# Ordering of the SP queue's broadcast of the row maxima into the shared `decay` buffer against the previous pair's output normalisation

A Trainium2 kernel in raw Bass, reviewed for correctness before it was run.

## The reference

~~~python
import numpy as np
import jax
import jax.numpy as jnp
def _softmax(x, axis=-1):
    return jax.nn.softmax(x, axis=axis)
def _gelu(x):
    return jax.nn.gelu(x, approximate=True)
def _silu(x):
    return jax.nn.silu(x)
def _sigmoid(x):
    return jax.nn.sigmoid(x)
def _layernorm(x, axis=-1, eps=1e-05):
    m = jnp.mean(x, axis=axis, keepdims=True)
    v = jnp.var(x, axis=axis, keepdims=True)
    return (x - m) / jnp.sqrt(v + eps)
def _scatter_add(tgt, idx, src, axis=0):
    return tgt.at[idx].add(src)
def _segment_sum(src, seg, n):
    return jax.ops.segment_sum(src, seg, n)
kernel_name = 'mk_xattn_ffn_d1_seqx_r4_3c2c3c'
def setup_inputs(seed: int=0):
    np.random.seed(seed)
    _w = jnp.asarray
    def _rec_inputs():
        import jax
        import jax.numpy as jnp
        _rk = jax.random.key(seed)
        x = -0.0002928 + 1 * jax.random.normal(jax.random.fold_in(_rk, 1), (16, 256, 256), jnp.float32)
        _lenS = 256 - jax.random.randint(jax.random.fold_in(_rk, 7), (16,), 0, max(1, 256 // 4) + 1, jnp.int32)
        _lenS2 = 256 - jax.random.randint(jax.random.fold_in(_rk, 8), (16,), 0, max(1, 256 // 4) + 1, jnp.int32)
        _ctx_1024P = jax.random.normal(jax.random.fold_in(_rk, 11), (16, 16, 256), jnp.float32)
        _ctx_1024c = jax.random.dirichlet(jax.random.fold_in(_rk, 511), 0.3 * jnp.ones((16,), jnp.float32), (16, 256))
        _ctx_1024t = jnp.einsum('bsk,bkd->bsd', _ctx_1024c, _ctx_1024P)
        _ctx_1024t = _ctx_1024t * jax.lax.rsqrt(jnp.mean(jnp.square(_ctx_1024t)) + 1e-12) * 0.953939
        ctx_1024 = -1.39393e-06 + 0.999914 * (_ctx_1024t + 0.3 * jax.random.normal(jax.random.fold_in(_rk, 611), (16, 256, 256), jnp.float32))
        return (x, ctx_1024)
    x, ctx_1024 = _rec_inputs()
    def _L0_xattn_setup():
        import jax, jax.numpy as jnp
        import numpy as np
        B, S, DIM, NH = (2, 512, 256, 8)
        DH = DIM // NH
        GATE_SOFT_CAP = 15.0
        BACKEND_EPS = 5e-05
        NORM_EPS = 1e-06
        def _mlstm_parallel(q, k, v, i_pre, f_pre):
            log_fg = jax.nn.log_sigmoid(f_pre)
            lf_cs = jnp.cumsum(log_fg, axis=-1)
            lf = jnp.concatenate([jnp.zeros_like(lf_cs[..., :1]), lf_cs], axis=-1)
            log_d = lf[..., 1:, None] - lf[..., None, 1:] + i_pre[..., None, :]
            t_idx = jnp.arange(q.shape[2])
            mask = t_idx[:, None] >= t_idx[None, :]
            log_d = jnp.where(mask, log_d, -jnp.inf)
            m = jnp.max(log_d, axis=-1, keepdims=True)
            d_mat = jnp.exp(log_d - m)
            scores = jnp.einsum('bhtd,bhsd->bhts', q, k) * (1.0 / np.sqrt(DH))
            s_mat = scores * d_mat
            denom = jnp.maximum(jnp.abs(jnp.sum(s_mat, axis=-1, keepdims=True)), jnp.exp(-m)) + BACKEND_EPS
            return jnp.einsum('bhts,bhsd->bhtd', s_mat, v) / denom
        key = jax.random.key(seed)
        kq, kk, kv, kw = jax.random.split(key, 4)
        q = jax.random.normal(kq, (B, S, DIM), dtype=jnp.float32)
        k = jax.random.normal(kk, (B, S, DIM), dtype=jnp.float32)
        v = jax.random.normal(kv, (B, S, DIM), dtype=jnp.float32)
        ifgate_w = 0.02 * jax.random.normal(kw, (2 * NH, 3 * DIM), dtype=jnp.float32)
        ifgate_b = jnp.concatenate([jnp.full((NH,), -10.0, dtype=jnp.float32), jnp.linspace(3.0, 6.0, NH, dtype=jnp.float32)])
        outnorm_w = jnp.zeros((DIM,), dtype=jnp.float32)
        return {'q': q, 'k': k, 'v': v, 'ifgate_w': ifgate_w, 'ifgate_b': ifgate_b, 'outnorm_w': outnorm_w}
    _L0_xattn_all = _L0_xattn_setup()
    _L0_xattn_in = {k: v for k, v in _L0_xattn_all.items() if k in ('ifgate_w', 'ifgate_b', 'outnorm_w')}
    del _L0_xattn_all
    def _L0_ffn_setup():
        import jax, jax.numpy as jnp
        import numpy as np
        D_IN, D_HID = (256, 1024)
        def _ternary(key, shape):
            return jax.random.randint(key, shape, -1, 2).astype(jnp.float32)
        def _tlin(x, w, s):
            return jnp.einsum('bsi,oi->bso', x, w) * s
        key = jax.random.key(seed)
        ks = jax.random.split(key, 12)
        inv = lambda fan: 1.0 / np.sqrt(fan).astype(np.float32)
        return {'x': jax.random.normal(ks[0], (4, 512, D_IN), dtype=jnp.float32), 'w1_w': _ternary(ks[1], (D_HID, D_IN)), 'w1_s': jax.random.uniform(ks[2], (D_HID,), dtype=jnp.float32) * inv(D_IN), 'w2_w': _ternary(ks[3], (D_HID, D_IN)), 'w2_s': jax.random.uniform(ks[4], (D_HID,), dtype=jnp.float32) * inv(D_IN), 'h1_w': _ternary(ks[5], (D_HID, D_HID)), 'h1_s': jax.random.uniform(ks[6], (D_HID,), dtype=jnp.float32) * inv(D_HID), 'h2_w': _ternary(ks[7], (D_HID, D_HID)), 'h2_s': jax.random.uniform(ks[8], (D_HID,), dtype=jnp.float32) * inv(D_HID), 'w3_w': _ternary(ks[9], (D_IN, D_HID)), 'w3_s': jax.random.uniform(ks[10], (D_IN,), dtype=jnp.float32) * inv(D_HID)}
    _L0_ffn_all = _L0_ffn_setup()
    _L0_ffn_in = {k: v for k, v in _L0_ffn_all.items() if k in ('w1_w', 'w1_s', 'w2_w', 'w2_s', 'h1_w', 'h1_s', 'h2_w', 'h2_s', 'w3_w', 'w3_s')}
    del _L0_ffn_all
    return {'x': x, 'ctx_1024': ctx_1024, 'L0_xattn_ifgate_w': _L0_xattn_in['ifgate_w'], 'L0_xattn_ifgate_b': _L0_xattn_in['ifgate_b'], 'L0_xattn_outnorm_w': _L0_xattn_in['outnorm_w'], 'L0_ffn_w1_w': _L0_ffn_in['w1_w'], 'L0_ffn_w1_s': _L0_ffn_in['w1_s'], 'L0_ffn_w2_w': _L0_ffn_in['w2_w'], 'L0_ffn_w2_s': _L0_ffn_in['w2_s'], 'L0_ffn_h1_w': _L0_ffn_in['h1_w'], 'L0_ffn_h1_s': _L0_ffn_in['h1_s'], 'L0_ffn_h2_w': _L0_ffn_in['h2_w'], 'L0_ffn_h2_s': _L0_ffn_in['h2_s'], 'L0_ffn_w3_w': _L0_ffn_in['w3_w'], 'L0_ffn_w3_s': _L0_ffn_in['w3_s']}
def reference(x, ctx_1024, L0_xattn_ifgate_w, L0_xattn_ifgate_b, L0_xattn_outnorm_w, L0_ffn_w1_w, L0_ffn_w1_s, L0_ffn_w2_w, L0_ffn_w2_s, L0_ffn_h1_w, L0_ffn_h1_s, L0_ffn_h2_w, L0_ffn_h2_s, L0_ffn_w3_w, L0_ffn_w3_s):
    import jax
    import jax.numpy as jnp
    def _L0_xattn_ref(q, k, v, ifgate_w, ifgate_b, outnorm_w):
        import jax, jax.numpy as jnp
        import numpy as np
        B, S, DIM, NH = (2, 512, 256, 8)
        DH = DIM // NH
        GATE_SOFT_CAP = 15.0
        BACKEND_EPS = 5e-05
        NORM_EPS = 1e-06
        def _mlstm_parallel(q, k, v, i_pre, f_pre):
            log_fg = jax.nn.log_sigmoid(f_pre)
            lf_cs = jnp.cumsum(log_fg, axis=-1)
            lf = jnp.concatenate([jnp.zeros_like(lf_cs[..., :1]), lf_cs], axis=-1)
            log_d = lf[..., 1:, None] - lf[..., None, 1:] + i_pre[..., None, :]
            t_idx = jnp.arange(q.shape[2])
            mask = t_idx[:, None] >= t_idx[None, :]
            log_d = jnp.where(mask, log_d, -jnp.inf)
            m = jnp.max(log_d, axis=-1, keepdims=True)
            d_mat = jnp.exp(log_d - m)
            scores = jnp.einsum('bhtd,bhsd->bhts', q, k) * (1.0 / np.sqrt(DH))
            s_mat = scores * d_mat
            denom = jnp.maximum(jnp.abs(jnp.sum(s_mat, axis=-1, keepdims=True)), jnp.exp(-m)) + BACKEND_EPS
            return jnp.einsum('bhts,bhsd->bhtd', s_mat, v) / denom
        b, s, dim = q.shape
        gate_in = jnp.concatenate([q, k, v], axis=-1)
        pre = gate_in @ ifgate_w.T + ifgate_b
        pre = GATE_SOFT_CAP * jnp.tanh(pre / GATE_SOFT_CAP)
        i_pre = pre[..., :NH].transpose(0, 2, 1)
        f_pre = pre[..., NH:].transpose(0, 2, 1)
        qh = q.reshape(b, s, NH, DH).transpose(0, 2, 1, 3)
        kh = k.reshape(b, s, NH, DH).transpose(0, 2, 1, 3)
        vh = v.reshape(b, s, NH, DH).transpose(0, 2, 1, 3)
        h = _mlstm_parallel(qh, kh, vh, i_pre, f_pre)
        rrms = jax.lax.rsqrt(jnp.mean(h * h, axis=-1, keepdims=True) + NORM_EPS)
        gain = (1.0 + outnorm_w).reshape(1, NH, 1, DH)
        h = h * rrms * gain
        return h.transpose(0, 2, 1, 3).reshape(b, s, dim)
    def _L0_ffn_ref(x, w1_w, w1_s, w2_w, w2_s, h1_w, h1_s, h2_w, h2_s, w3_w, w3_s):
        import jax, jax.numpy as jnp
        import numpy as np
        D_IN, D_HID = (256, 1024)
        def _ternary(key, shape):
            return jax.random.randint(key, shape, -1, 2).astype(jnp.float32)
        def _tlin(x, w, s):
            return jnp.einsum('bsi,oi->bso', x, w) * s
        h = jax.nn.silu(_tlin(x, w1_w, w1_s)) * _tlin(x, w2_w, w2_s)
        h = jax.nn.gelu(_tlin(h, h1_w, h1_s), approximate=False)
        h = jax.nn.gelu(_tlin(h, h2_w, h2_s), approximate=False)
        return _tlin(h, w3_w, w3_s)
    x = x + _L0_xattn_ref(_layernorm(x, axis=-1), ctx_1024, ctx_1024, L0_xattn_ifgate_w, L0_xattn_ifgate_b, L0_xattn_outnorm_w)
    x = x + _L0_ffn_ref(_layernorm(x, axis=-1), L0_ffn_w1_w, L0_ffn_w1_s, L0_ffn_w2_w, L0_ffn_w2_s, L0_ffn_h1_w, L0_ffn_h1_s, L0_ffn_h2_w, L0_ffn_h2_s, L0_ffn_w3_w, L0_ffn_w3_s)
    return x
_drawn_inputs = setup_inputs
def setup_inputs(seed=0):
    import zlib
    import numpy as np
    out = dict(_drawn_inputs(seed))
    spreads = {'L0_xattn_outnorm_w': (0.0, 0.1)}
    factors = {}
    for name, (base, spread) in spreads.items():
        noise = np.random.default_rng([zlib.crc32(name.encode()), seed]).standard_normal(out[name].shape)
        drawn = base * np.exp(spread * noise) if base else spread * noise
        out[name] = jnp.asarray(drawn.astype(out[name].dtype))
    for name, factor in factors.items():
        out[name] = (out[name] * factor).astype(out[name].dtype)
    return out
~~~

## The kernel before

This version failed with a data race:

~~~text
RaceCondition: Single-core race (core 0)
WRITE(decay) without proper synchronization with prior op WRITE(decay) that updates s_mall0 to 32, but this WRITE only waited on s_mall0 >= 16. The prior op is SDMA packets on HWDGE queue of SP (qSPDynamicHW) engines 0,1,2,3,4,5,6,7,8,9,10,11,12,13,14,15 (#15 on engine 0).
Prior Instruction I-76 :  SP DMACopy wait:S[s_pv]>=4 out=[dt.float32@decay_set:[[4096, 128], [1, 2048]]] in=[dt.float32@m_rows_set:[[0, 128], [1, 2048]]] queue=qSPDynamicHW mode=Copy oob_is_err=True cce_op=AluOpType.bypass single_packet=False ant_dge_precooked=True  update:S[s_mall0]+=16
Current Instruction I-2098 : DVE TensorTensor wait:S[s_mix]>=3 out=[dt.float32@decay_set:[[4096, 128], [1, 1024]]] in=[dt.float32@num_set:[[1056, 128], [33, 32], [1, 32]], dt.float32@num_set:[[1056, 128], [33, 32], [1, 32]]] op=AluOpType.mult  update:S[s_mix]++1
~~~

Parts that the change does not touch are left out, as marked.

~~~python
from contextlib import ExitStack
import numpy as np
import concourse.bass as bass
from concourse import mybir
ALU = mybir.AluOpType
ACT = mybir.ActivationFunctionType
AX = mybir.AxisListType
F32 = mybir.dt.float32
F32R = mybir.dt.float32r
BF16 = mybir.dt.bfloat16
I32 = mybir.dt.int32
P = 128
BATCH, SEQ, DIM = 16, 256, 256
HEADS, DH = 8, 32
HID = 1024
TILES = SEQ // P
CH = DIM // P
KH = HID // P
ROWGRP = P // DH
DV = DH + 1
CAP = 15.0
SCORE_SCALE = float(1.0 / np.sqrt(DH))
BACKEND_EPS, RMS_EPS, LN_EPS = 5e-05, 1e-06, 1e-05
MASKED = 1e30
RSQRT_SEED = 0x5F3759DF
W = 2
PAIRS = BATCH // W
NT = W * SEQ
Q = W * TILES
BH = W * HEADS
UNIT = 1024
# ... lines 32 to 36 left out
UNITS = UNIT_W3 + KH * DIM // UNIT
COLS = UNITS * UNIT
LOADS = ((0, 2), (0, 2), (1, 2), (1, 2), (1, 1), (1, 3), (2, 4), (2, 4), (3, 2))
LAYERS = 4
GELU = 4
STAGE = 4
ROW_G, ROW_FLOOR, ROW_CHUNK = 0, 32, 64
ROWS = ROW_CHUNK + BH
GATE_COLS = ROW_FLOOR + BH
ROW_LOW = 64
SPLIT_COLS = ROW_LOW + GATE_COLS
SPLIT_WIDTH = SPLIT_COLS + HEADS
RSQRT_STEPS = 11
NORM_STEPS = 3 + RSQRT_STEPS
MIX_STEPS = 8 + RSQRT_STEPS + 1
GATE_STEPS = 3
SCAN_STEPS = 6
RESIDUAL_STEPS = 3
MASK_STEPS = W * CH
EXP_STEPS = W * CH
SMAT_STEPS = W * ROWGRP
def build(nc, x, ctx_tok, ctx_t, gate_w, gate_b, outnorm_w, w_cols, scales, w3_s, out):
    with ExitStack() as stack:
        def sb(name, shape, dt=F32):
            return stack.enter_context(nc.sbuf_tensor(name, shape, dt))
        def sem(name):
            return stack.enter_context(nc.semaphore(name))
        x1_kept = nc.dram_tensor("x1_kept", [PAIRS, P, Q, DIM], F32, kind="Internal").ap()
        m_rows = nc.dram_tensor("m_rows", [BH, SEQ], F32, kind="Internal").ap()
        wgt = sb("wgt", [P, COLS], F32R)
        h_hi = [sb(f"h_hi{n}", [P, KH, NT], F32R) for n in range(2)]
        h_lo = [sb(f"h_lo{n}", [P, KH, NT], F32R) for n in range(2)]
        z2_hi, z2_lo = h_hi[1][:, 0:CH], h_lo[1][:, 0:CH]
        keys_hi, keys_lo = h_hi[0][:, 4:4 + CH], h_lo[0][:, 4:4 + CH]
        normed_hi, normed_lo = h_hi[0][:, 6:6 + CH], h_lo[0][:, 6:6 + CH]
        decay = sb("decay", [P, BH * SEQ])
        stage = decay
        h_sq = decay[:, 0:Q * DIM]
        gw_in = decay[:, 0:3 * CH * 2 * HEADS].rearrange("p (c g) -> p c g", g=2 * HEADS)
        gw = decay[:, 128:128 + 2 * CH * 2 * HEADS].rearrange("p (c g) -> p c g", g=2 * HEADS)
        work = sb("work", [P, GELU, NT])
        xs = [sb(f"xs{n}", [P, Q, DIM]) for n in range(2)]
        z = sb("z", [P, Q, DIM])
        zT_buf = sb("zT", [P, CH, NT])
        ctxT_buf = sb("ctxT", [P, CH, NT])
        v_aug = sb("v_aug", [P, Q, HEADS, DV])
        rows = sb("rows", [ROWS, SEQ])
        state = sb("state", [P, W * HEADS * DV])
        num = sb("num", [P, Q * HEADS * DV])
        cols = sb("cols", [P, TILES, ROWS])
        e_cols = sb("e_cols", [P, TILES, 2, BH])
        floor = sb("floor", [P, W, TILES, HEADS])
        k_wt = num[:, 0:W * HEADS * DH].rearrange("p (b h d) -> p b h d", b=W, d=DH)
        heads = num[:].rearrange("p (n e) -> p n e", e=DV)
        z2 = num[:, 0:Q * DIM].rearrange("p (q d) -> p q d", q=Q)
        y_tmp = num[:, 0:Q * DIM].rearrange("p (b n) -> p b n", b=W)
        w3s_b = sb("w3s_b", [P, DIM])
        gain_b = sb("gain_b", [P, DIM])
        ident = sb("ident", [P, P])
        future = sb("future", [P, P])
        head_mask = sb("head_mask", [P, CH, ROWGRP, DV])
        gw_split = sb("gw_split", [P, 2 * CH, SPLIT_WIDTH], F32R)
        scl = sb("scl", [P, 4, KH])
        gb_in = sb("gb_in", [GATE_COLS, 1])
        gb = sb("gb", [GATE_COLS, 1])
        stats = sb("stats", [P, Q, 6])
        mv = sb("mv", [P, Q, 2])
        nw = sb("nw", [P, 4, Q])
        rms = sb("rms", [P, 4, Q * HEADS])
        den = sb("den", [P, 2, Q * HEADS])
        inexact = sb("inexact", [P, UNITS])
        inexact_sum = sb("inexact_sum", [P, 1])
        general = sb("general", [1, 1], I32)
        ones = sb("ones", [P, 1])
        ps_f = stack.enter_context(nc.psum_tensor("ps_f", [P, 4, NT], F32))
        ps_a = stack.enter_context(nc.psum_tensor("ps_a", [P, 4, NT], F32))
        s_alone = sem("s_alone")
        s_gb0 = sem("s_gb0")
        s_cleared = sem("s_cleared")
        s_const = sem("s_const")
        s_layer_const = sem("s_layer_const")
        s_gain = sem("s_gain")
        s_gw = sem("s_gw")
        s_gw_split = sem("s_gw_split")
        s_gb = sem("s_gb")
        s_ident = sem("s_ident")
        s_wgt = [sem(f"s_wgt{n}") for n in range(LAYERS)]
        s_raw = [sem(f"s_raw{n}") for n in range(2)]
        s_inexact = sem("s_inexact")
        s_inexact_sum = sem("s_inexact_sum")
        s_inexact_all = sem("s_inexact_all")
        s_general = sem("s_general")
        s_unit = [sem(f"s_unit{n}") for n in range(STAGE)]
        s_x1in = sem("s_x1in")
        s_zin = sem("s_zin")
        s_xin = [sem(f"s_xin{n}") for n in range(2)]
        s_ctxT = [sem(f"s_ctxT{n}") for n in range(2)]
        s_v = sem("s_v")
        s_norm1 = sem("s_norm1")
        s_z = sem("s_z")
        s_zT = sem("s_zT")
        s_zTe = sem("s_zTe")
        s_keys_hi = sem("s_keys_hi")
        s_keys_lo = sem("s_keys_lo")
        s_zhi = sem("s_zhi")
        s_zlo = sem("s_zlo")
        s_gate = sem("s_gate")
        s_gate_low = sem("s_gate_low")
        s_gate_sum = sem("s_gate_sum")
        s_gact = sem("s_gact")
        s_scan = sem("s_scan")
        s_mst = sem("s_mst")
        s_mall = [sem(f"s_mall{n}") for n in range(W)]
        s_colT = sem("s_colT")
        s_cols = sem("s_cols")
        s_ecols = sem("s_ecols")
        s_floor = sem("s_floor")
        s_mask = sem("s_mask")
        s_exp = sem("s_exp")
        s_qk = sem("s_qk")
        s_smat = sem("s_smat")
        s_kwt = sem("s_kwt")
        s_st = sem("s_st")
        s_state = sem("s_state")
        s_pv = sem("s_pv")
        s_farmm = sem("s_farmm")
        s_far = sem("s_far")
        s_near = sem("s_near")
        s_num = sem("s_num")
        s_mix = sem("s_mix")
        s_resid = sem("s_resid")
        s_x1kept = sem("s_x1kept")
        s_norm2 = sem("s_norm2")
        s_z2 = sem("s_z2")
        s_z2T = sem("s_z2T")
        s_z2hi = sem("s_z2hi")
        s_z2lo = sem("s_z2lo")
        s_ab = sem("s_ab")
        s_silu = sem("s_silu")
        s_hf = sem("s_hf")
        s_hi1 = sem("s_hi1")
        s_lo1 = sem("s_lo1")
        s_mm = sem("s_mm")
        s_gelu = sem("s_gelu")
        s_hi = sem("s_hi")
        s_lo = sem("s_lo")
        s_ymm = sem("s_ymm")
        s_ysc = sem("s_ysc")
        s_y = sem("s_y")
        s_out = sem("s_out")
        def first(j):
            return isinstance(j, int) and j == 0
        def early(j):
            return isinstance(j, int) and j == 1
        def zT(j):
            return work[:, 0:CH] if first(j) else zT_buf[:]
        def ctxT(j):
            return work[:, CH:2 * CH] if first(j) else ctxT_buf[:]
        def spare(j, n):
            return xs[1][:].rearrange("p q d -> p (q d)")[:, n * SEQ:(n + 1) * SEQ]
        def gate_low(j):
            return spare(j, 0)[0:GATE_COLS] if early(j) else decay[0:GATE_COLS, Q * DIM:Q * DIM + SEQ]
        def gate_sum(j):
            return spare(j, 1)[0:GATE_COLS] if early(j) else decay[0:GATE_COLS, Q * DIM + SEQ:Q * DIM + 2 * SEQ]
        def f_row(j):
            return spare(j, 2)[0:BH] if early(j) else state[0:BH, 0:SEQ]
        def m_row(j):
            return spare(j, 3)[0:BH] if early(j) else state[0:BH, SEQ:2 * SEQ]
        def gate_bank(j, n):
            return ps_f[:, n] if early(j) else ps_a[:, n]
        def resident(i):
            return xs[i % 2] if isinstance(i, int) else xs[0]
        def turn_of(i):
            return 2 * i % 4 if isinstance(i, int) else 0
        def reuse(eng, semaphore, value):
            if not (isinstance(value, int) and value <= 0):
                eng.wait_ge(semaphore, value)
        def score_tiles(b):
            return decay[:, b * HEADS * SEQ:(b + 1) * HEADS * SEQ].rearrange("p (c r n) -> p c r n", c=CH, r=ROWGRP)
        def decay_of(b, h, t):
            at = ((b * HEADS + h) * TILES + t) * P
            return decay[:, at:at + P]
        ORDER = [u for n in range(N_W1) for u in (UNIT_W1 + n, UNIT_W2 + n)] + list(range(UNIT_H1, UNITS))
        PER_SLOT = [len(range(n, UNITS, STAGE)) for n in range(STAGE)]
        def weights_in(eng, layer):
            eng.wait_ge(s_wgt[layer], 16 * sum(n == layer for n, _ in LOADS))
        def unit_landed(i, u):
            q = ORDER.index(u)
            return s_unit[q % STAGE], 16 * (PER_SLOT[q % STAGE] * i + q // STAGE + 1)
        def if_general(eng, path):
            eng.wait_ge(s_general, 1)
            with eng.If(eng.value_load(general[0:1, 0:1]) != 0):
                with eng.Fori(0, PAIRS) as i:
                    path(i)
        block = stack.enter_context(nc.Block())
        def raw(n):
            return decay[:, n % 2 * 3 * UNIT // 2:n % 2 * 3 * UNIT // 2 + UNIT]
        def marks(n):
            return decay[:, n % 2 * 3 * UNIT // 2 + UNIT:(n % 2 + 1) * 3 * UNIT // 2].bitcast(BF16)
        @block.sync
        def _(sp):
            def load_z(j):
                reuse(sp, s_zT, j)
                sp.dma_start(z[:], x[j]).then_inc(s_zin, 16)
            def load_ctxT(j):
                reuse(sp, s_qk, W * (j - 1) if j > 1 else 0)
                sp.dma_start(ctxT(j), ctx_t[j]).then_inc(s_ctxT[j % 2], 16)
            def load_v(j):
                reuse(sp, s_pv, Q * j)
                reuse(sp, s_kwt, j)
                sp.dma_start(v_aug[:], ctx_tok[j]).then_inc(s_v, 16)
            def load_x(j):
                if early(j):
                    sp.wait_ge(s_scan, SCAN_STEPS * 2)
                    sp.wait_ge(s_mst, 16 * 2)
                reuse(sp, s_out, 16 * (j - 1))
                sp.dma_start(xs[j % 2][:], x[j]).then_inc(s_xin[j % 2], 16)
            def keep_rows(j):
                sp.wait_ge(s_scan, SCAN_STEPS * j + 3)
                for b in range(W):
                    reuse(sp, s_mall[b], 16 * j)
                sp.dma_start(m_rows, m_row(j)).then_inc(s_mst, 16)
            def spread_max(j):
                sp.wait_ge(s_mst, 16 * j + 16)
                reuse(sp, s_pv, Q * j)
                for b in range(W):
                    part = slice(b * HEADS, (b + 1) * HEADS)
                    sp.dma_start(decay[:, b * HEADS * SEQ:(b + 1) * HEADS * SEQ].rearrange("p (h t) -> p h t", h=HEADS),
                                 m_rows[part].rearrange("(o h) t -> o h t", o=1).to_broadcast([P, HEADS, SEQ]))\
                      .then_inc(s_mall[b], 16)
            def keep_x1(j):
                sp.wait_ge(s_resid, RESIDUAL_STEPS * (j + 1))
                sp.dma_start(x1_kept[j], xs[j % 2][:]).then_inc(s_x1kept, 16)
            def store(i):
                sp.wait_ge(s_y, W * (i + 1))
                sp.dma_start(out[i], xs[i % 2][:]).then_inc(s_out, 16)
            def load_raw(n):
                if n < 2:
                    sp.wait_ge(s_mix, MIX_STEPS * PAIRS)
                else:
                    sp.wait_ge(s_inexact, n - 1)
                sp.dma_start(raw(n), w_cols[:, n * UNIT:(n + 1) * UNIT]).then_inc(s_raw[n % 2], 16)
            load_z(0)
            sp.dma_start(gw_in, gate_w).then_inc(s_gw, 16)
            load_ctxT(0)
            sp.wait_ge(s_gb0, 1)
            sp.dma_start(gb_in[:], gate_b).then_inc(s_const, 16)
            load_z(1)
            load_ctxT(1)
            load_v(0)
            load_x(0)
            sp.dma_start(gain_b[:], outnorm_w.to_broadcast([P, DIM])).then_inc(s_gain, 16)
            sp.dma_start(scl[:], scales).then_inc(s_layer_const, 16)
            sp.dma_start(w3s_b[:], w3_s.to_broadcast([P, DIM])).then_inc(s_layer_const, 16)
            keep_rows(0)
            spread_max(0)
            keep_rows(1)
            spread_max(1)
            load_v(1)
            load_x(1)
            keep_x1(0)
            for i in range(PAIRS):
                j, g = i + 1, i + 2
                if j < PAIRS and j > 1:
                    load_x(j)
                if g < PAIRS:
                    load_z(g)
                    load_ctxT(g)
                    load_v(g)
                if j < PAIRS:
                    keep_x1(j)
                if g < PAIRS:
                    keep_rows(g)
                    spread_max(g)
                if i == PAIRS - 1:
                    for n in range(UNITS):
                        load_raw(n)
                store(i)
            sp.wait_ge(s_x1kept, 16 * PAIRS)
            sp.wait_ge(s_out, 16 * PAIRS)
            def general_path(i):
                g = PAIRS + i
                sp.wait_ge(s_out, 16 * g)
                sp.sem_inc(s_alone, 1)
                sp.dma_start(xs[0][:], x1_kept[bass.ds(i, 1)].rearrange("b p q d -> (b p) q d")).then_inc(s_x1in, 16)
                for q, u in enumerate(ORDER):
                    if q < STAGE:
                        sp.wait_ge(s_ymm, Q * g)
                    elif q < 2 * STAGE:
                        sp.wait_ge(s_ab, KH * g + (KH // 2 if q < STAGE + 2 else KH))
                    else:
                        sp.wait_ge(s_mm, 2 * KH * g + q - 2 * STAGE + 1)
                    sp.sem_inc(s_alone, 1)
                    sp.dma_start(stage[:, q % STAGE * UNIT:(q % STAGE + 1) * UNIT], w_cols[:, u * UNIT:(u + 1) * UNIT])\
                      .then_inc(s_unit[q % STAGE], 16)
                sp.wait_ge(s_y, W * g + W)
                sp.sem_inc(s_alone, 1)
                sp.dma_start(out[bass.ds(i, 1)].rearrange("b p q d -> (b p) q d"), xs[0][:]).then_inc(s_out, 16)
                sp.wait_ge(s_out, 16 * g + 16)
                sp.sem_inc(s_alone, 1)
            if_general(sp, general_path)
        @block.gpsimd
        def _(pool):
            pool.memset(gb_in[:], 0.0).then_inc(s_gb0, 1)
            def load_weights(loads):
                for n in loads:
                    layer, units = LOADS[n]
                    start = sum(u for _, u in LOADS[:n]) * UNIT
                    part = slice(start, start + units * UNIT)
                    pool.dma_start(wgt[:, part], w_cols[:, part]).then_inc(s_wgt[layer], 16)
            def weigh_keys(j):
                pool.wait_ge(s_ecols, j + 1)
                pool.wait_ge(s_v, 16 * j + 16)
                reuse(pool, s_z2T, j)
                for b in range(W):
                    w = e_cols[:, 0, 1, b * HEADS:(b + 1) * HEADS].rearrange("p (h o) -> p h o", o=1).to_broadcast([P, HEADS, DH])
                    last = pool.tensor_tensor(k_wt[:, b], v_aug[:, b * TILES, :, 0:DH], w, ALU.mult)
                last.then_inc(s_kwt, 1)
            def split_keys_low(j):
                pool.wait_ge(s_keys_hi, j + 1)
                pool.tensor_tensor(keys_lo, ctxT(j), keys_hi.bitcast(F32), ALU.subtract).then_inc(s_keys_lo, 1)
            def split_normed_low(j):
                pool.wait_ge(s_zhi, j + 1)
                pool.tensor_tensor(normed_lo, zT(j), normed_hi.bitcast(F32), ALU.subtract).then_inc(s_zlo, 1)
            pool.memset(ident[:], 0.0).then_inc(s_ident, 1)
            pool.memset(head_mask[:], SCORE_SCALE).then_inc(s_ident, 1)
            pool.memset(future[:], 0.0).then_inc(s_ident, 1)
            pool.memset(ones[:], 1.0).then_inc(s_ident, 1)
            pool.wait_ge(s_ident, 4)
            pool.affine_select(out=ident[:], in_=ident[:], compare_op=ALU.not_equal, fill=1.0, base=0,
                               pattern=[[-1, P]], channel_multiplier=1).then_inc(s_ident, 1)
            load_weights((0, 1))
            pool.affine_select(out=future[:], in_=future[:], compare_op=ALU.is_ge, fill=MASKED, base=0,
                               pattern=[[1, P]], channel_multiplier=-1).then_inc(s_ident, 1)
            pool.affine_select(out=head_mask[:], in_=head_mask[:], compare_op=ALU.is_ge, fill=0.0, base=0,
                               pattern=[[0, CH], [-DH, ROWGRP], [0, DV]], channel_multiplier=1).then_inc(s_ident, 1)
            pool.wait_ge(s_ident, 7)
            pool.affine_select(out=head_mask[:], in_=head_mask[:], compare_op=ALU.is_ge, fill=0.0, base=DH - 1,
                               pattern=[[0, CH], [DH, ROWGRP], [0, DV]], channel_multiplier=-1).then_inc(s_ident, 1)
            split_keys_low(0)
            split_normed_low(0)
            load_weights((2, 3))
            split_keys_low(1)
            split_normed_low(1)
            load_weights((4, 5))
            weigh_keys(0)
            load_weights((6, 7, 8))
            for i in range(PAIRS):
                j, g = i + 1, i + 2
                if j < PAIRS:
                    weigh_keys(j)
                if g < PAIRS:
                    split_keys_low(g)
                    split_normed_low(g)
            def general_path(i):
                pool.sem_inc(s_alone, 1)
            if_general(pool, general_path)
        @block.scalar
        def _(act):
            def split_keys(j):
                act.wait_ge(s_ctxT[j % 2], 16 * (j // 2) + 16)
                reuse(act, s_gate, j)
                if j >= 2:
                    act.wait_ge(s_mm, 2 * KH * (j - 2) + KH)
                act.activation(keys_hi, ctxT(j), ACT.Copy).then_inc(s_keys_hi, 1)
            def take_zT(j):
                act.wait_ge(s_zT, j + 1)
                source = ps_f[:, 0:CH] if early(j) else ps_a[:, 0:CH]
                act.activation(zT(j), source, ACT.Copy).then_inc(s_zTe, 1)
                reuse(act, s_gate, j)
                if j >= 2:
                    act.wait_ge(s_mm, 2 * KH * (j - 2) + KH)
                act.activation(normed_hi, source, ACT.Copy).then_inc(s_zhi, 1)
            def take_gate_low(j):
                act.wait_ge(s_gate, j + 1)
                act.activation(gate_low(j), gate_bank(j, 2)[ROW_LOW:SPLIT_COLS, 0:SEQ], ACT.Copy).then_inc(s_gate_low, 1)
            def soft_cap(j):
                act.wait_ge(s_gate_sum, j + 1)
                act.activation(rows[0:GATE_COLS], gate_sum(j), ACT.Tanh, bias=gb[:], scale=1.0 / CAP).then_inc(s_gact, 1)
            def softplus(j):
                act.preload_act_table_set("natural_log_exp_and_others")
                act.wait_ge(s_gact, GATE_STEPS * j + 1)
                if j >= 2:
                    act.wait_ge(s_num, j)
                act.activation(f_row(j), rows[ROW_FLOOR:GATE_COLS], ACT.Exp, scale=-CAP).then_inc(s_gact, 1)
                act.wait_ge(s_gact, GATE_STEPS * j + 2)
                act.activation(f_row(j), f_row(j), ACT.Ln, bias=1.0).then_inc(s_gact, 1)
            def take_cols(j):
                act.wait_ge(s_colT, j + 1)
                reuse(act, s_mask, MASK_STEPS * j)
                act.activation(cols[:].rearrange("p t r -> p (t r)"), gate_bank(j, 2)[:, SEQ:SEQ + TILES * ROWS], ACT.Copy)\
                   .then_inc(s_cols, 1)
            def decay_cols(j):
                act.wait_ge(s_cols, j + 1)
                reuse(act, s_num, j)
                for k, r0 in enumerate((ROW_FLOOR, ROW_CHUNK)):
                    last = act.activation(e_cols[:, :, k, :], cols[:, :, r0:r0 + BH], ACT.Exp)
                last.then_inc(s_ecols, 1)
            def decays(j):
                for n in range(EXP_STEPS):
                    act.wait_ge(s_mask, MASK_STEPS * j + n + 1)
                    part = decay[:, n * ROWGRP * SEQ:(n + 1) * ROWGRP * SEQ]
                    act.activation(part, part, ACT.Exp, scale=-1.0).then_inc(s_exp, 1)
            def take_near(j):
                act.wait_ge(s_pv, Q * j + W)
                dst = num[:].rearrange("p (b t e) -> p b t e", b=W, t=TILES)[:, :, 0]
                act.activation(dst, ps_a[:, 2:4, 0:HEADS * DV], ACT.Copy).then_inc(s_near, 1)
            def take_z2T(j):
                act.wait_ge(s_z2T, j + 1)
                act.activation(z2_hi, ps_a[:, 0:CH], ACT.Copy).then_inc(s_z2hi, 1)
            def silu(i, m):
                bank = (turn_of(i) + 2 * m) % 4
                act.wait_ge(s_ab, KH * i + m + 1)
                act.activation(work[:, m % 2], ps_f[:, bank], ACT.Silu, scale=scl[:, 0, m:m + 1]).then_inc(s_silu, 1)
            def hi_1(i, m):
                act.wait_ge(s_hf, KH * i + m + 1)
                act.activation(h_hi[0][:, m], work[:, 2 + m % 2], ACT.Copy).then_inc(s_hi1, 1)
            def gelu(i, layer, m):
                n = 2 * KH * i + KH * layer + m
                act.wait_ge(s_mm, n + 1)
                if layer == 0 and m < GELU:
                    act.wait_ge(s_lo1, KH * i + KH)
                else:
                    act.wait_ge(s_lo, n - GELU + 1)
                act.activation(work[:, m % GELU], ps_f[:, (turn_of(i) + m) % 4], ACT.Gelu,
                               scale=scl[:, 2 + layer, m:m + 1]).then_inc(s_gelu, 1)
# ... lines 463 to 520 left out
        def _(dve):
# ... lines 522 to 645 left out
            def mix_divide(j):
                count[s_mix] = 0
                base = MIX_STEPS * j
                total = heads[:, :, DH]
                dve.wait_ge(s_near, j + 1)
                dve.wait_ge(s_num, j + 1)
                dve.wait_ge(s_floor, j + 1)
                link(s_mix, base, dve.scalar_tensor_tensor(den[:, 0], total, -1.0, total, ALU.mult, ALU.max))
                link(s_mix, base, dve.scalar_tensor_tensor(den[:, 0], den[:, 0], BACKEND_EPS,
                                                           floor[:].rearrange("p b t h -> p (b t h)"), ALU.add, ALU.max))
                link(s_mix, base, dve.reciprocal(den[:, 1], den[:, 0]))
            def mix_square(j):
                base = MIX_STEPS * j
                sq = h_sq.rearrange("p (n d) -> p n d", d=DH)
                link(s_mix, base, dve.tensor_tensor(sq, heads[:, :, 0:DH], heads[:, :, 0:DH], ALU.mult))
                link(s_mix, base, dve.tensor_reduce(rms[:, 2], sq, AX.X, ALU.add))
                link(s_mix, base, dve.tensor_tensor(rms[:, 2], rms[:, 2], den[:, 1], ALU.mult))
                link(s_mix, base, dve.scalar_tensor_tensor(rms[:, 2], rms[:, 2], 1.0 / DH, den[:, 1], ALU.mult, ALU.mult))
                link(s_mix, base, dve.tensor_scalar(rms[:, 0], rms[:, 2], RMS_EPS, None, ALU.add))
            def mix_rsqrt(j):
                base = MIX_STEPS * j
                rsqrt(s_mix, base, rms, Q * HEADS)
                link(s_mix, base, dve.tensor_tensor(den[:, 0], rms[:, 3], den[:, 1], ALU.mult))
                assert count[s_mix] == MIX_STEPS
            def residual(j):
                n = RESIDUAL_STEPS * j
# ... lines 672 to 1054 left out
def kernel(x, ctx_1024, L0_xattn_ifgate_w, L0_xattn_ifgate_b, L0_xattn_outnorm_w, L0_ffn_w1_w, L0_ffn_w1_s, L0_ffn_w2_w,
# ... lines 1056 to 1087 left out
    args = {n: nc.dram_tensor(n, a.shape, F32, kind="ExternalInput").ap() for n, a in arrays.items()}
    out = nc.dram_tensor("out", (PAIRS, P, Q, DIM), F32, kind="ExternalOutput").ap()
# ... lines 1090 to 1093 left out
~~~

## The change

`decay` holds the decay matrix of one pair and also lends its first `Q*DIM` columns to `h_sq`, the squares that the head RMS norm sums. The broadcast of the next pair's maxima must therefore wait until the previous pair's squares have been reduced, as well as until its score products have been consumed. The change makes `spread_max(j)` wait for step 5 of the previous pair's `s_mix` chain, which is the reduction that last reads `h_sq`. The prologue can then still prepare pair 1 early.

~~~diff
--- before.py
+++ after.py
@@ -258,8 +258,10 @@
                 sp.dma_start(m_rows, m_row(j)).then_inc(s_mst, 16)
             def spread_max(j):
                 sp.wait_ge(s_mst, 16 * j + 16)
                 reuse(sp, s_pv, Q * j)
+                if j:
+                    sp.wait_ge(s_mix, MIX_STEPS * (j - 1) + 5)
                 for b in range(W):
                     part = slice(b * HEADS, (b + 1) * HEADS)
                     sp.dma_start(decay[:, b * HEADS * SEQ:(b + 1) * HEADS * SEQ].rearrange("p (h t) -> p h t", h=HEADS),
                                  m_rows[part].rearrange("(o h) t -> o h t", o=1).to_broadcast([P, HEADS, SEQ]))\
~~~

## The check

The check is the build for the chip, then a run in the instruction-level simulator with its race detector on. The run must end, and the outputs must be finite and agree with the reference within bounds. The ways it can end:

A. it passes
B. a data race: two accesses to the same memory (SBUF, PSUM or DRAM) that nothing orders, a PSUM bank conflict among them
C. a semaphore race: a wait that different increments can meet, or an increment or clear that is not ordered with a wait and can change what the wait sees
D. deadlock or hang: instructions wait on each other for ever, whether the build finds the cycle, the simulator stops, or the run times out
E. NaN or inf turns up in an output or on the way
F. wrong values: finite, but they differ from the reference by more than the check allows
G. a read of memory that was never written or still holds another tile's data, or an access out of bounds
H. the build refuses the kernel: no space, an operand or instruction that the hardware rules do not allow, or a check of the builder such as low-precision accumulation
I. the chip stops the program with an error

## The review, before the run

**The reported race.** `h_sq = decay[:, 0:Q*DIM]` covers columns 0 to 1023. `spread_max(1)` for `b = 0` writes columns 0 to 2047. `mix_divide` makes `s_mix` steps 1 to 3, the square is step 4 and `tensor_reduce(rms[:, 2], sq, ...)` is step 5. `MIX_STEPS` is 8+11+1 = 20. The new wait is 20·(j−1)+5, so for j=1 it is `s_mix >= 5`. Both the write and the only later read of `h_sq` are then finished. Only DVE's `link` chain is seen to raise `s_mix`, and it never falls, so the wait has one meaning. This pair of accesses is closed.

**Later trips.** In loop trip i, `keep_x1(j)` waits for `s_resid >= 3*(j+1)` before `spread_max(g)`. Residual j follows mix j, so the new wait adds nothing there. Only j=1 changes behaviour.

**Deadlock.** SP now holds `spread_max(1)`, `load_v(1)` and `load_x(1)` until `mix_square(0)` has reduced.
- The race message shows DVE had waited only for `s_mall0 >= 16` at that square. DVE's masks of pair 1 therefore come later in its program.
- `weigh_keys(1)`, which consumes `load_v(1)`, already waits for `s_z2T >= 1`, which lies after mix 0.
- `xs[1]` as x(1) is needed only by residual 1.

No cycle appears.

**Checked and found safe.**
- `m_rows`: `keep_rows(j)` waits for both `s_mall` at 16·j, and `spread_max(j)` waits for `s_mst` at 16·j+16.
- Pair 1's scratch in `xs[1]`: `load_x(1)` waits for `s_scan >= 12` and `s_mst >= 32`.
- `decay` against the PV reads: `s_pv >= Q*j` is kept.
- `gate_low` and `gate_sum` of pair 2 use columns 1024 to 1535, disjoint from `h_sq`. They are consumed before `keep_rows(2)` and `spread_max(2)`.
- `load_raw` waits for `s_mix >= 20*PAIRS`.
- Shapes, dtypes and numerics are untouched.

**The place of least trust: `load_ctxT`.** The buffers are `work[:, CH:2*CH] if first(j) else ctxT_buf[:]`. Pair 0 has its own home, and every pair from 1 on shares one buffer. `load_ctxT(2)` therefore overwrites ctxT(1).

Its guard is `reuse(sp, s_qk, W * (j - 1) if j > 1 else 0)`, which gives 2 for j=2. If `s_qk` rises once per batch row, W=2 per pair, 2 means only that qk(0) is done. Freeing ctxT(1) needs qk(1), which is 4. The formula fits two alternating buffers, not one. The neighbouring guards follow the single-buffer rule: `s_zT` at j and `s_pv` at Q·j.

Another ordering could rescue it. Before `load_ctxT(2)`, SP has waited for scan 1, pv(0), mix 0 and residual 0. None of these implies qk(1):
- FFN rotates through all four `ps_f` banks, so steady-state scores must sit in `ps_a`. One batch row fills 8·256 = 2048 columns, all four banks.
- `z2T(0)` needs `ps_a[:, 0:CH]`, and pair 1's scores drain only after `spread_max(1)`, its masks and its exponentials. qk(1) therefore lands after residual 0.
- The keys cannot come from `keys_hi` either. It lies in `h_hi[0]`, which the FFN reuses, so the scores must read ctxT.

The DMA can then write `ctxT_buf` while PE still has to read ctxT(1). That PE read would have waited for `s_ctxT1 >= 16`, not for the new DMA on `s_ctxT0`. The earlier run stopped at `mix_square(0)`, before this point, so it does not vouch for the line. The PE code is not shown. A different count on `s_qk` for pair 0 would make the guard right.

Other hidden early-path hazards, such as pair 1's use of `ps_f` bank 2 against FFN 0, also lie beyond the point where that run stopped.

Chances: A 34%, B 57%, C 2%, D 3%, E 0.5%, F 2%, G 0.5%, H 0.5%, I 0.5%.

Forecast: B

## The result

The version failed with a data race.

~~~text
RaceCondition: Single-core race (core 0)
READ(ctxT) without proper synchronization with prior op WRITE(ctxT) that updates s_ctxT0 to 32, but this READ only waited on s_ctxT0 >= 16. The prior op is SDMA packets on HWDGE queue of SP (qSPDynamicHW) engines 0,1,2,3,4,5,6,7,8,9,10,11,12,13,14,15 (#21 on engine 0).
Prior Instruction I-90 :  SP DMACopy wait:S[s_qk]>=2 out=[dt.float32@ctxT_set:[[1024, 128], [1, 1024]]] in=[dt.float32@ctx_t_set+262144:[[1024, 128], [1, 1024]]] queue=qSPDynamicHW mode=Copy oob_is_err=True cce_op=AluOpType.bypass single_packet=False ant_dge_precooked=True  update:S[s_ctxT0]+=16
Current Instruction I-4809 :  PE Matmult wait:S[s_num]>=1 out=[dt.float32@ps_a_set:[[2048, 128], [1, 128]]] in=[dt.float32@zT_set:[[1024, 32], [1, 128]], dt.float32@ctxT_set:[[1024, 32], [1, 128]]] start_tensor_calc=True stop_tensor_calc=True tile_size=(32, 128) tile_position=(0, 0) 
~~~

## The repair

A later version passed the same check. Against the failing version:

~~~diff
--- before.py
+++ after.py
@@ -233,19 +233,19 @@
             return decay[:, n % 2 * 3 * UNIT // 2:n % 2 * 3 * UNIT // 2 + UNIT]
         def marks(n):
             return decay[:, n % 2 * 3 * UNIT // 2 + UNIT:(n % 2 + 1) * 3 * UNIT // 2].bitcast(BF16)
         @block.sync
         def _(sp):
             def load_z(j):
                 reuse(sp, s_zT, j)
                 sp.dma_start(z[:], x[j]).then_inc(s_zin, 16)
             def load_ctxT(j):
-                reuse(sp, s_qk, W * (j - 1) if j > 1 else 0)
+                reuse(sp, s_qk, W * j if j > 1 else 0)
                 sp.dma_start(ctxT(j), ctx_t[j]).then_inc(s_ctxT[j % 2], 16)
             def load_v(j):
                 reuse(sp, s_pv, Q * j)
                 reuse(sp, s_kwt, j)
                 sp.dma_start(v_aug[:], ctx_tok[j]).then_inc(s_v, 16)
             def load_x(j):
                 if early(j):
                     sp.wait_ge(s_scan, SCAN_STEPS * 2)
                     sp.wait_ge(s_mst, 16 * 2)
~~~

## Why

**The fault.** `ctxT(j)` returns `work[:, CH:2 * CH] if first(j) else ctxT_buf[:]`. Pair 0 has a home of its own, and every pair from 1 on uses the single buffer `ctxT_buf`. So `load_ctxT(2)` overwrites the keys of pair 1 and must wait until pair 1's score matmuls have read them.

The guard is `reuse(sp, s_qk, W * (j - 1) if j > 1 else 0)`. With W = 2 and j = 2 it gives `s_qk >= 2`. Taking two increments of `s_qk` per pair, 2 says only that pair 0's scores are done. Pair 0's scores never used `ctxT_buf`. The value would suit two buffers used in turn, where pair j replaces pair j−2.

**The writer in the message.** I-90 shows `wait:S[s_qk]>=2` and a source at `ctx_t_set+262144`. One pair holds 128 · 1024 = 131072 elements, so this is pair 2. It raises `s_ctxT[2 % 2]`, which is `s_ctxT0`, from pair 0's 16 to 32. In SP's code it sits in loop trip i = 0, where g = 2, right after `load_z(2)`.

**The reader.** I-4809 is a PE matmul on `zT_set` and `ctxT_set`, waiting for `s_num>=1`. Pair 0's scores would read `work`, so this belongs to a later pair. `s_num>=1` fits pair 1. Its operand `ctxT_set` starts at offset 0, which is key chunk 0 of the pair's first batch row.

The detector names the DMA as the prior operation. Pair 2's load had been released while pair 1's keys still had to be read. PE had seen `s_ctxT0 >= 16`, pair 0's load, and nothing tied it to the value 32.

SP's earlier waits do not close the gap. Before I-90 it has passed `spread_max(1)`, `load_v(1)`, `load_x(1)`, `keep_x1(0)` and `load_z(2)`. The waits on `s_mix`, `s_pv`, `s_kwt`, `s_resid`, `s_scan`, `s_mst` and `s_zT` there do not wait for pair 1's scores.

**The repair.** `W * j if j > 1 else 0` gives 4 for j = 2 and 2j after that, so SP waits for the scores of every pair before j. This orders the DMA after the last score read of the buffer, so it cures the race rather than silencing the check.

The exemption for j = 1 stays correct, because `load_ctxT(1)` is the first write of `ctxT_buf`. Only the writer's wait was changed and the check then passed. This also rules out the reading in which pair 2's own matmul failed to wait for 32, since that fault would have remained.

**What had nothing to do with it.** The added `sp.wait_ge(s_mix, MIX_STEPS * (j - 1) + 5)` did not cause this. The `load_ctxT` guard was already there in the version before, whose run stopped at I-2098, at the race on `decay`. The new run got past that instruction to I-4809, and the passing version keeps the wait. The change cured its own race and let the run reach the next one.

**Not settled.** The PE lines that raise `s_qk` are not printed. Two increments per pair rests on the `W` in the guard and on the repaired value passing. For j of 3 and more the old guard was one pair short in the same way, but neither failing run printed here reached those trips.

## On a chip

Yes, it can do harm: pair 1's scores could be formed against pair 2's keys, or a mixture of both, giving finite wrong values without an error. The Trainium skill ("Trainium Architecture — The Big Picture") says that engines run in parallel, are ordered only by semaphores, and that unsynchronised access to the same memory is a real hazard. How often it would strike depends on timing and was not run.

## The review in hindsight

The review was right in letter, buffer and cause. The deciding step was to set the guard beside the buffer's definition: "The formula fits two alternating buffers, not one." It then worked out 2 against the needed 4, which is the repaired value for j = 2. It also named the DMA's semaphore, `s_ctxT0`, as the message later did.

It did not stop at the changed line. It noted that the earlier run had ended before this place and so "does not vouch for the line". Its argument that the scores sit in `ps_a` and read `ctxT` was borne out by the operands of I-4809.

One step rested on inference. "qk(1) therefore lands after residual 0" was derived from inferred bank use. The message agrees with it for the matmul reported: I-90, which SP issues after `keep_x1(0)` has waited for residual 0, is named as prior to I-4809. The clearing of the new `s_mix` wait, including the absence of a deadlock, held in the version that passed.

## What to carry to other kernels

When a race is repaired, the run that reported it says nothing about instructions after the one at which it stopped, so the guards further on must be read as if never tested. For each reload, count how many distinct buffers the trips really alternate between and derive the wait from that. With one shared buffer, the load of an item must be ordered after all readers of the item that it overwrites there. A special home for the first item, or semaphores picked by `j % 2`, does not make the buffer a double one.
